# A change to a kernel

A Trainium2 kernel in Tile for eight cores. Each change is traced through the code before it is run; then its result is given, and at the end why.

## The inputs

From the reference program:

~~~python
kernel_name = 'mk_adaln_d1_jaxref_r8_32950c'
~~~

The reference program's inputs, by name, type and shape, before any split over the cores:

~~~text
L0_attn_x: bfloat16 [8, 512, 128]
L0_attn_w_q: bfloat16 [8, 8, 16]
L0_attn_w_k: bfloat16 [8, 8, 16]
L0_attn_w_v: bfloat16 [8, 8, 16]
L0_ffn_gate_w: bfloat16 [128, 32]
L0_ffn_shared_gate_w: bfloat16 [128, 256]
L0_ffn_shared_up_w: bfloat16 [128, 256]
L0_ffn_shared_down_w: bfloat16 [256, 128]
L0_ffn_routed_gate_w: bfloat16 [32, 128, 256]
L0_ffn_routed_up_w: bfloat16 [32, 128, 256]
L0_ffn_routed_down_w: bfloat16 [32, 256, 128]
L0_c: bfloat16 [8, 128]
L0_wmod: bfloat16 [128, 768]
~~~

## The kernel

This version passes the check below. Parts that the changes do not touch are left out, as marked.

~~~python
import contextlib
import itertools
import ml_dtypes
import numpy as np
from concourse import bass, mybir
from concourse.kernels.custom_comms.operand import DstId, remote_transfer
from concourse.libnrt import (
    TRN2_NUM_CORES_PER_NODE,
    PhysicalAddress,
    get_dma_mask_from_physical,
    logical_to_physical_core_id,
)
F32 = mybir.dt.float32
BF16 = mybir.dt.bfloat16
F16 = mybir.dt.float16
ALU = mybir.AluOpType
ACT = mybir.ActivationFunctionType
AX = mybir.AxisListType
GROUPS = [list(range(8))]
T, D, E, FF, NT = 512, 128, 32, 256, 4
C = 32
CAP = C
NX = 2
XB = 1024
CS = C + 1
OFF = 2048
NG = E * C // 128
NODE = TRN2_NUM_CORES_PER_NODE
ALL = ("core_a", "core_b", "hbm")
def input_shard_spec():
    return {"L0_attn_x": (ALL, None, None), "L0_c": (ALL, None)}
PIECES = [(0, range(1, 2)), (0, range(2, 4)), (1, range(1, 2)), (0, range(4, 8)), (1, range(2, 4)), (1, range(4, 8))]
def _phys(arm, rank):
    first = arm.logical - arm.logical % 8
    return logical_to_physical_core_id(first % NODE + rank, arm.node_id_4 & 1, trn_type="TRN2")
def _rank0(arm):
    return arm.pa.phys - arm.pa.phys % 8 + _phys(arm, 0) % 8
def _arrivals(arm, ranks):
    chip = arm.pa.phys - arm.pa.phys % 8
    return sum(get_dma_mask_from_physical(chip + _phys(arm, r) % 8, _rank0(arm)).bit_count() for r in ranks)
def _pack(parts):
    cols, spans, at = [], {}, 0
    for name, a in parts:
        raw = np.ascontiguousarray(a).view(np.uint16).reshape(128, -1)
        spans[name] = (at, at + raw.shape[1])
        at += raw.shape[1]
        cols.append(raw)
    return np.concatenate(cols, axis=1).view(ml_dtypes.bfloat16), spans
# ... lines 49 to 73 left out
    slots = (es[:, None] * CS + np.arange(C)[None, :]).reshape(-1) - OFF
# ... lines 75 to 100 left out
def kernel(tc, ins, outs):
    nc = tc.nc
    V, A, P, S, G = nc.vector, nc.scalar, nc.tensor, nc.sync, nc.gpsimd
# ... lines 104 to 114 left out
    ):
        turn_of = itertools.count()
        def big(shape, dt, name, k=None):
            return PS.tile(shape, dt, name=name, tag=f"big{next(turn_of) % 3 if k is None else k}", bufs=1)
        sm = lambda shape, dt, name: PS.tile(shape, dt, name=name, tag="sm", bufs=2)
        A.preload_act_table_set("natural_log_exp_and_others")
        onesb = K.tile([128, 128], BF16, name="onesb")
        G.memset(onesb[:], 1.0)
        eps = K.tile([128, 1], F32, name="eps")
        G.memset(eps[:], 1e-5)
        past = K.tile([128, 1], F32, name="past")
        G.memset(past[:], 0.0)
        every = [K.tile([128, len(PIECES[n][1]), NT * D // 2], BF16, name=f"every{n}") for n in range(len(PIECES))]
        for e in every:
            G.memset(e[:], 0.0)
        vhs = [K.tile([128, 2, 129], F16, name=f"vh{h}") for h in range(2)]
        for h in range(2):
            G.memset(vhs[h][:, :, 128:129], 1.0)
        x_sb = K.tile([128, NT, D], BF16, name="x_sb")
        S.dma_start(out=x_sb[:], in_=x[0].rearrange("(i p) d -> p i d", p=128))
        c_col = K.tile([128, 1], BF16, name="c_col")
        with nc.allow_non_contiguous_dma("column"):
            S.dma_start(out=c_col[:], in_=c[:, :].rearrange("o d -> d o"))
        wsm = K.tile([8, 3, 128], BF16, name="wsm")
        for n, nm in enumerate("qkv"):
            S.dma_start(out=wsm[:, n, :], in_=ins["L0_attn_w_" + nm][:, :, :].rearrange("q d h -> q (d h)"))
        wmod = K.tile([128, 6 * D], BF16, name="wmod")
        S.dma_start(out=wmod[:], in_=ins["L0_wmod"][:, :])
        cat = K.tile([128, ca_np.shape[1]], BF16, name="cat")
        S.dma_start(out=cat[:], in_=ca_d[:, :])
        rope = K.tile([128, 2, 2, 256], F32, name="rope")
        for h in range(2):
            S.dma_start(out=rope[:, h, :, :], in_=rope_d[h])
        cbt = K.tile([128, cb_np.shape[1]], BF16, name="cbt")
        S.dma_start(out=cbt[:], in_=cb_d[:, :])
        gatew = K.tile([128, E], BF16, name="gatew")
        S.dma_start(out=gatew[:], in_=ins["L0_ffn_gate_w"][:, :])
        cxt = K.tile([128, cx_np.shape[1]], BF16, name="cxt")
        S.dma_start(out=cxt[:], in_=cx_d[:, :])
        sgu = K.tile([128, 2, FF], BF16, name="sgu")
        S.dma_start(out=sgu[:, 0, :], in_=ins["L0_ffn_shared_gate_w"][:, :])
        S.dma_start(out=sgu[:, 1, :], in_=ins["L0_ffn_shared_up_w"][:, :])
        sdn = K.tile([128, 2, D], BF16, name="sdn")
        S.dma_start(out=sdn[:], in_=ins["L0_ffn_shared_down_w"][:, :].rearrange("(j p) d -> p j d", p=128))
        wgu, wdn = [], []
        for g in range(NG):
            gu = K.tile([128, 4, 2, FF], BF16, name=f"wgu{g}")
            dn = K.tile([128, 4, 2, D], BF16, name=f"wdn{g}")
            es = slice(4 * g, 4 * g + 4)
            S.dma_start(out=gu[:, :, 0, :], in_=ins["L0_ffn_routed_gate_w"][es].rearrange("e h f -> h e f"))
            S.dma_start(out=gu[:, :, 1, :], in_=ins["L0_ffn_routed_up_w"][es].rearrange("e h f -> h e f"))
            S.dma_start(out=dn[:], in_=ins["L0_ffn_routed_down_w"][es].rearrange("e (j p) d -> p e j d", j=2))
            wgu.append(gu)
            wdn.append(dn)
        def view(t, spans, name, dt=BF16):
            lo, hi = spans[name]
            ap = t[:, lo:hi]
            return ap if dt == BF16 else ap.bitcast(dt)
        identf, identb, ident16 = view(cat, ca_s, "identf", F32), view(cat, ca_s, "identb"), view(cat, ca_s, "ident16", F16)
        blk, sel = view(cat, ca_s, "blk"), view(cat, ca_s, "sel")
        maskb, tri = view(cbt, cb_s, "mask"), view(cbt, cb_s, "tri")
        cen, e33, iotac = view(cbt, cb_s, "cen", F32), view(cbt, cb_s, "e33", F32), view(cbt, cb_s, "iotac", F32)
        iota_s, ones16 = view(cbt, cb_s, "iotas", F16), view(cbt, cb_s, "ones16", F16)
        ranks_r, ranks_c, before = view(cxt, cx_s, "ranks", F16), view(cxt, cx_s, "ranksc", F32), view(cxt, cx_s, "before", F32)
        ecol, units = view(cxt, cx_s, "ecol", F32), view(cxt, cx_s, "units", F32)
        ALL4 = {mybir.EngineType.PE, mybir.EngineType.DVE, mybir.EngineType.Activation, mybir.EngineType.Pool}
        def moments(src, i, mv):
            st = W.tile([128, 6], F32, name="st")
            V.bn_stats(st[:], src)
            V.bn_aggr(mv[:, i, :], st[:])
        def rstd(out_, var, n):
            lv = W.tile([128, n], F32, name="lv", tag="lv", padded_shape=[128, 2])
            A.activation(lv[:], var, ACT.Ln, bias=eps[:])
            A.activation(out_, lv[:], ACT.Exp, scale=-0.5)
        mv1 = K.tile([128, NT, 2], F32, name="mv1")
        rs1 = K.tile([128, NT], F32, name="rs1")
        ec = K.tile([128, 1], F32, name="ec")
        sg1 = K.tile([128, 1], F32, name="sg1")
        schl = K.tile([128, 2], BF16, name="schl")
        mcol = K.tile([128, 6], F32, name="mcol")
        wb = K.tile([128, 5, 128], BF16, name="wb")
        gcol = K.tile([128, 2], F32, name="gcol")
        rope_t, qT, kT, vhi, vlo = {}, {}, {}, [], []
        t1s = {}
        def affine_in(tp):
            hT = W.tile([128, 256], F32, name="hT")
            A.activation(hT[:], tp[:], ACT.Identity, bias=mcol[:, 0:1], scale=mcol[:, 1:2])
            hh = W.tile([128, 256], BF16, name="hh")
            V.tensor_copy(hh[:], hT[:])
            hl = W.tile([128, 256], BF16, name="hl")
            return hh, hl, hT
        def affine_low(hh, hl, hT):
            V.tensor_tensor(hl[:], hT[:], hh[:], ALU.subtract)
        def project(n, h, hh, hl, _):
            pj = big([128, 2, 256], F32, "pj")
            for s in range(2):
                P.matmul(pj[:, s, :], wb[:, 2 * n + s, :], hh[:], start=True, stop=False)
                P.matmul(pj[:, s, :], wb[:, 2 * n + s, :], hl[:], start=False, stop=True)
            rope_t[n, h] = pj
        def rotate_mul(n, h):
            t1s[n, h] = W.tile([128, 2, 256], F32, name="t1")
            V.tensor_tensor(t1s[n, h][:], rope_t[n, h][:], rope[:, h, :, :], ALU.mult)
        def rotate_add(n, h):
            qt = K.tile([128, 256], F32, name=f"qk{n}{h}")
            (V if n else G).tensor_tensor(qt[:], t1s[n, h][:, 0, :], t1s[n, h][:, 1, :], ALU.add)
            (qT, kT)[n][h] = qt
        def rotate(n, h):
            rotate_mul(n, h)
            rotate_add(n, h)
        def values(hh, hl, _):
            vp = sm([128, 2, 128], F32, "vp")
            for k in range(2):
                ts = slice(128 * k, 128 * k + 128)
                P.matmul(vp[:, k, :], hh[:, ts], wb[:, 4, :], start=True, stop=False)
                P.matmul(vp[:, k, :], hl[:, ts], wb[:, 4, :], start=False, stop=True)
            return vp
        def values_out(h, vp):
            v32 = W.tile([128, 2, 128], F32, name="v32")
            V.tensor_tensor(v32[:], vp[:], ga_r[:].unsqueeze(1).broadcast_to([128, 2, 128]), ALU.mult)
            vh = vhs[h]
            A.copy(vh[:, :, 0:128], v32[:])
            vl = K.tile([128, 2, 128], F16, name=f"vl{h}")
            G.tensor_tensor(vl[:], v32[:], vh[:, :, 0:128], ALU.subtract)
            for k in range(2):
                vhi.append(vh[:, k, :])
                vlo.append(vl[:, k, :])
        def column_pair(col, name):
            c2 = K.tile([128, 2], BF16, name=name + "_c")
            G.tensor_copy(c2[:, 0:1], col)
            G.tensor_tensor(c2[:, 1:2], col, c2[:, 0:1], ALU.subtract)
            cf = K.tile([128, 2], F32, name=name + "_f")
            G.tensor_copy(cf[:], c2[:])
            return cf
        def row_of(cf, name):
            dg = K.tile([128, 2, 128], BF16, name=name + "_d")
            for h in range(2):
                A.mul(dg[:, h, :], identb, cf[:, h : h + 1])
            return dg
        def row_end(dg, name, r_ps):
            for h in range(2):
                P.matmul(r_ps, onesb[:], dg[:, h, :], start=(h == 0), stop=(h == 1))
            r = K.tile([128, 128], F32, name=name)
            A.copy(r[:], r_ps)
            return r
        misc = PS.tile([128, 512], F32, name="misc", tag="xs1", bufs=1)
        idle = PS.tile([128, 512], F32, name="idle", tag="xs0", bufs=1)
        def warm(n, cols=512):
            for _ in range(n):
                P.matmul(idle[:, 0:cols], onesb[:], onesb[:].unsqueeze(1).broadcast_to([128, cols // 128, 128]), start=True, stop=True)
        order = contextlib.ExitStack()
        order.enter_context(tc.manual_schedule(engines=ALL4))
        warm(10)
        A.activation(ec[:], c_col[:], ACT.Exp, scale=-1.0)
        st = [W.tile([128, 6], F32, name="st") for _ in range(NT)]
# ... lines 269 to 272 left out
        aggr(0)
        V.tensor_scalar(ec[:], ec[:], 1.0, None, ALU.add)
        stats(2)
        aggr(1)
        rstd(rs1[:, 0:2], mv1[:, 0:2, 1], 2)
        V.reciprocal(sg1[:], ec[:])
        stats(3)
        aggr(2)
# ... lines 281 to 283 left out
        V.scalar_tensor_tensor(schl[:, 1:2], sg1[:], c_col[:], schl[:, 0:1], ALU.mult, ALU.subtract)
        tp0 = sm([128, 256], F32, "tp")
        tp1 = sm([128, 256], F32, "tp")
        xn = K.tile([128, NT, D], F32, name="xn")
        def xnorm(i, tp):
            V.tensor_scalar(xn[:, i, :], x_sb[:, i, :], mv1[:, i, 0:1], rs1[:, i : i + 1], ALU.subtract, ALU.mult)
            P.transpose(tp[:, 128 * (i % 2) : 128 * (i % 2) + 128], xn[:, i, :], identf)
        wx_ps = big([128, 3, 128], F32, "wx_ps")
        P.matmul(wx_ps[:], sel[0:8, :], wsm[:], start=True, stop=True)
        mcol_ps = big([128, 6], F32, "mcol_ps")
        for i in range(6):
            plus1 = i % 3 == 1
            for h in range(2):
                P.matmul(mcol_ps[:, i : i + 1], wmod[:, 128 * i : 128 * i + 128], schl[:, h : h + 1], start=(h == 0), stop=(h == 1 and not plus1))
            if plus1:
                P.matmul(mcol_ps[:, i : i + 1], identb, onesb[:, 0:1], start=False, stop=True)
        xnorm(0, tp0)
        xnorm(1, tp0)
# ... lines 302 to 306 left out
        for s in range(2):
            G.tensor_copy(dst[:, :, :, s : s + 1], src[:, :, :, 1 - s : 2 - s])
        warm(3)
        xnorm(2, tp1)
        xnorm(3, tp1)
        m = mcol[:, 2:6:3]
        sgn = K.tile([128, 2], F32, name="sgn")
        ab = K.tile([128, 2], F32, name="ab")
        ga_c = K.tile([128, 2], BF16, name="ga_c")
        ga_f = K.tile([128, 2], F32, name="ga_f")
# ... lines 317 to 319 left out
        affine_low(*hid0)
        V.tensor_scalar(ab[:], ab[:], 0.25, None, ALU.max)
        V.tensor_tensor(wb[:, 4, :], wx_ps[:, 2, :], blk, ALU.mult)
        warm(1)
        project(0, 0, *hid0)
        hid1 = affine_in(tp1)
        V.scalar_tensor_tensor(gcol[:], sgn[:], -1.0, ab[:], ALU.add, ALU.mult)
        affine_low(*hid1)
        V.tensor_copy(ga_c[:, 0:1], gcol[:, 0:1])
        project(1, 0, *hid0)
        rotate(0, 0)
        V.tensor_tensor(ga_c[:, 1:2], gcol[:, 0:1], ga_c[:, 0:1], ALU.subtract)
        rotate_mul(1, 0)
        V.tensor_copy(ga_f[:], ga_c[:])
        rotate_add(1, 0)
        ga_d = row_of(ga_f, "ga_r")
        project(0, 1, *hid1)
        project(1, 1, *hid1)
        vp0 = values(*hid0)
        ga_r = row_end(ga_d, "ga_r", misc[:, 320:448])
        gw32 = K.tile([128, E], F32, name="gw32")
        g1 = K.tile([128, E], F32, name="g1")
        sb32 = K.tile([128, 128], F32, name="sb32")
        g20 = K.tile([128, 2, E], F32, name="g20")
        scb = K.tile([128, 2, 128], BF16, name="scb")
        mrow = K.tile([128, 2, 128], F32, name="mrow")
        sb_r, cb_r = mrow[:, 0, :], mrow[:, 1, :]
        def router():
            g2_ps = misc[:, 0:64].rearrange("p (n e) -> p n e", n=2)
            P.matmul(g2_ps[:, 0, :], cen, g1[:], start=True, stop=True)
            P.matmul(g2_ps[:, 1, :], sb32[:], gw32[:], start=True, stop=True)
            A.copy(g20[:], g2_ps)
        def ln2_rows():
            mrow_ps = misc[:, 64:320]
            for h in range(2):
                P.matmul(mrow_ps, scb[:, h, :], wmod[:, 384:640], start=(h == 0), stop=False)
            P.matmul(mrow_ps[:, 128:256], identb, onesb[:], start=False, stop=True)
            A.copy(mrow[:], mrow_ps.rearrange("p (a d) -> p a d", a=2))
        mv2 = K.tile([128, NT, 2], F32, name="mv2")
        rs2 = K.tile([128, NT], F32, name="rs2")
        x1b = K.tile([128, T], BF16, name="x1b")
        h2 = K.tile([128, NT, D], BF16, name="h2")
        hTb = K.tile([128, T], BF16, name="hTb")
        slot = K.tile([128, NT], F32, name="slot")
        score = K.tile([128, NT], F32, name="score")
        oh = K.tile([128, NT, E], BF16, name="oh")
        dgs = K.tile([128, NT, 128], F16, name="dgs")
        xs_ps = [PS.tile([128, 512], F32, name=f"xs_ps{h}", tag=f"xs{h}", bufs=1) for h in range(2)]
        before_silu = []
        sts = {}
        sps, nms, rls, lgss, lmaxs, ess, wss, nmrs = ({} for _ in range(8))
        pes, pTs, yts, zts, x1s, x1Ts, hts, pgs = ({} for _ in range(8))
        def scores(i):
            n = i + 1
            q = qT[i // 2][:, 128 * (i % 2) : 128 * (i % 2) + 128]
            sp = big([128, n * 128], F32, "sp")
            for j in range(0, n, 2):
                w = min(2, n - j) * 128
                last = j + 2 >= n
                P.matmul(sp[:, 128 * j : 128 * j + w], q, kT[j // 2][:, 0:w], start=True, stop=not last)
            P.matmul(sp[:, 128 * i : 128 * n], identb, maskb, start=False, stop=True)
            sps[i] = sp
        def row_max(i):
            nms[i] = W.tile([128, 1], F32, name="nm")
            V.reduce_max(nms[i][:], sps[i][:], axis=AX.X, negate=True)
        def expo(i):
            pe = W.tile([128, (i + 1) * 128], F16, name="pe", tag="pe", padded_shape=[128, 512])
            before_silu.append(A.activation(pe[:], sps[i][:], ACT.Exp, bias=nms[i][:]))
            pes[i] = pe
        def turn_p(i):
            n = i + 1
            if i < 3:
                pt_ps = PS.tile([128, n * 128], F16, name="pt_ps", tag="acc", bufs=1)
            else:
                pt_ps = big([128, n * 128], F16, "pt_ps", 1)
            for j in range(n):
                P.transpose(pt_ps[:, 128 * j : 128 * j + 128], pes[i][:, 128 * j : 128 * j + 128], ident16)
            sps[i] = pt_ps
        def turned_p(i):
            pTs[i] = W.tile([128, (i + 1) * 128], F16, name="pT", tag="pT", padded_shape=[128, 512])
            A.copy(pTs[i][:], sps[i][:])
        def attend(i):
            n, pr, k = i + 1, i // 2, i % 2
            if pr not in yts:
                yts[pr] = sm([128, 2, 129], F32, "yt")
            yt = yts[pr]
            for j in range(n):
                pj = pTs[i][:, 128 * j : 128 * j + 128]
                P.matmul(yt[:, k, :], pj, vhi[j], start=(j == 0), stop=False)
                P.matmul(yt[:, k, 0:128], pj, vlo[j], start=False, stop=(j == n - 1))
        def residual(pr):
            yt = yts[pr]
            zt = zts[pr] = big([128, 512], F32, "zt", 2) if pr else sm([128, 512], F32, "zt")
            rl = W.tile([128, 2], F32, name="rl")
            V.reciprocal(rl[:], yt[:, :, 128])
            x1 = x1s[pr] = W.tile([128, 2, D], F32, name="x1")
            for k in range(2):
                V.scalar_tensor_tensor(x1[:, k, :], yt[:, k, 0:128], rl[:, k : k + 1], x_sb[:, 2 * pr + k, :], ALU.mult, ALU.add)
                P.transpose(zt[:, 128 * k : 128 * k + 128], x1[:, k, :], identf)
        def stats2(pr, k):
            st = sts[pr, k] = W.tile([128, 6], F32, name="st")
            V.bn_stats(st[:], x1s[pr][:, k, :])
        def aggr2(pr, k):
            V.bn_aggr(mv2[:, 2 * pr + k, :], sts[pr, k][:])
        def rstd2(pr):
            rstd(rs2[:, 2 * pr : 2 * pr + 2], mv2[:, 2 * pr : 2 * pr + 2, 1], 2)
        def x1_turned(pr):
            x1Ts[pr] = W.tile([128, 256], F32, name="x1T")
            A.copy(x1Ts[pr][:], zts[pr][:, 0:256])
        def norm_bias(pr):
            ps = slice(2 * pr, 2 * pr + 2)
            nmrs[pr] = W.tile([128, 2], F32, name="nmr")
            V.scalar_tensor_tensor(nmrs[pr][:], mv2[:, ps, 0], -1.0, rs2[:, ps], ALU.mult, ALU.mult)
        def normed(i):
            pr, k = i // 2, i % 2
            ht = W.tile([128, D], BF16, name="ht")
            A.activation(ht[:], x1s[pr][:, k, :], ACT.Identity, bias=nmrs[pr][:, k : k + 1], scale=rs2[:, i : i + 1])
            hm = W.tile([128, D], F32, name="hm")
            G.tensor_tensor(hm[:], ht[:], cb_r, ALU.mult)
            G.tensor_tensor(h2[:, i, :], hm[:], sb_r, ALU.add)
        def logits_mm(pr):
            for k in range(2):
                P.matmul(zts[pr][:, 256 + 32 * k : 288 + 32 * k], x1Ts[pr][:, 128 * k : 128 * k + 128], g20[:, 0, :], start=True, stop=True)
        def logits(pr):
            lgs = lgss[pr] = W.tile([128, 2, E], F32, name="lgs")
            for k in range(2):
                lg = zts[pr][:, 256 + 32 * k : 288 + 32 * k]
                V.scalar_tensor_tensor(lgs[:, k, :], lg, rs2[:, 2 * pr + k : 2 * pr + k + 1], g20[:, 1, :], ALU.mult, ALU.add)
        def logit_max(pr):
            lmaxs[pr] = W.tile([128, 2], F32, name="lmax")
            V.tensor_reduce(lmaxs[pr][:], lgss[pr][:], AX.X, ALU.max)
        def chosen(pr):
            V.tensor_tensor(oh[:, 2 * pr : 2 * pr + 2, :], lgss[pr][:], lmaxs[pr][:].unsqueeze(2).broadcast_to([128, 2, E]), ALU.is_equal)
        def score_exp(pr):
            ess[pr] = W.tile([128, 2], F32, name="es_")
            before_silu.append(A.activation(ess[pr][:], lmaxs[pr][:], ACT.Exp, scale=-1.0))
        def score_add(pr):
            V.tensor_scalar(ess[pr][:], ess[pr][:], 1.0, None, ALU.add)
        def score_end(pr):
            V.reciprocal(score[:, 2 * pr : 2 * pr + 2], ess[pr][:])
        def ranks(pr):
            cum, ps = zts[pr][:, 320:384], slice(2 * pr, 2 * pr + 2)
            P.matmul(cum, tri, oh[:, ps, :].rearrange("p i e -> p (i e)"), start=True, stop=False)
            P.matmul(cum[:, E : 2 * E], onesb[:], oh[:, 2 * pr, :], start=False, stop=(pr == 0))
            for j in range(2 * pr):
                P.matmul(cum, onesb[:], oh[:, j : j + 1, :].broadcast_to([128, 2, E]), start=False, stop=(j == 2 * pr - 1))
        def slot_base(pr):
            ws = wss[pr] = W.tile([128, 2, E], F32, name="ws")
            e33b = e33.unsqueeze(1).broadcast_to([128, 2, E])
            V.scalar_tensor_tensor(ws[:], oh[:, 2 * pr : 2 * pr + 2, :], -float(OFF), e33b, ALU.mult, ALU.add)
        def slot_sum(pr):
            us = wss[pr, 1] = W.tile([128, 2, E], F32, name="us")
            cum = zts[pr][:, 320:384].rearrange("p (i e) -> p i e", i=2)
            V.scalar_tensor_tensor(us[:], cum, float(C), wss[pr][:], ALU.min, ALU.add)
        def slots(pr):
            V.tensor_reduce(slot[:, 2 * pr : 2 * pr + 2], wss[pr, 1][:], AX.X, ALU.min)
        def build(i, hs):
            pg = W.tile([128, 512 * len(hs)], BF16, name="pg", tag=f"pg{len(hs)}", bufs=3)
            lo = 512 * hs[0]
            V.tensor_scalar(pg[:], iota_s[:, lo : lo + 512 * len(hs)], slot[:, i : i + 1], score[:, i : i + 1], ALU.is_equal, ALU.mult)
            for h in hs:
                pgs[i, h] = pg[:, 512 * h - lo : 512 * h - lo + 512]
        def turn_h(pr):
            ht_ps = zts[pr][:, 384:512].bitcast(BF16)
            for k in range(2):
                P.transpose(ht_ps[:, 128 * k : 128 * k + 128], h2[:, 2 * pr + k, :], identb)
        def h_turned(pr):
            A.copy(hTb[:, 256 * pr : 256 * pr + 256], zts[pr][:, 384:512].bitcast(BF16))
        def x1_low(pr):
            G.tensor_copy(x1b[:, 256 * pr : 256 * pr + 256], x1Ts[pr][:])
        def gather(i, h):
            P.matmul(xs_ps[h][:], h2[:, i, :], pgs[i, h], start=(i == 0), stop=(i == NT - 1))
        def slot_diag(i):
            G.tensor_scalar(dgs[:, i, :], ident16, slot[:, i : i + 1], None, ALU.mult)
        gps, ups, acts = {}, {}, {}
        def shared_up(j, h):
            cs = slice(256 * h, 256 * h + 256)
            if j not in gps:
                gps[j] = big([128, T], F32, "gp", 2 * j)
                ups[j] = big([128, T], F32, "up", 1) if j == 0 else sm([128, T], F32, "up1")
            P.matmul(gps[j][:, cs], sgu[:, 0, 128 * j : 128 * j + 128], hTb[:, cs], start=True, stop=True)
            P.matmul(ups[j][:, cs], sgu[:, 1, 128 * j : 128 * j + 128], hTb[:, cs], start=True, stop=True)
        def shared_silu(j):
            sg = W.tile([128, T], BF16, name="sgl")
            A.activation(sg[:], gps[j][:], ACT.Silu)
            gps[j] = sg
        def shared_mul(j):
            at = W.tile([128, T], BF16, name="at")
            V.tensor_tensor(at[:], ups[j][:], gps[j][:], ALU.mult)
            acts[j] = at
        def shared_down(j):
            for i in range(NT):
                P.matmul(acc[:, i, :], acts[j][:, i::4], sdn[:, j, :], start=False, stop=False, skip_group_check=True)
        xsT = K.tile([128, E * C], BF16, name="xsT")
        srow_sb = K.tile([128, T], F16, name="srow_sb")
        gus, sgs, avs, ogs, ptgs, dps = ({} for _ in range(6))
        def up_gate(g):
            bank = (3, 0, 1, 2)[g % 4]
            shape = [128, 2, 2, 128]
            gu = big(shape, F32, "gu", bank) if bank < 3 else PS.tile(shape, F32, name="gu", tag="xs0", bufs=1)
            for j in range(4):
                xe = xsT[:, 128 * g + 32 * j : 128 * g + 32 * j + 32]
                for n in range(2):
                    for f in range(2):
                        P.matmul(gu[:, n, f, 32 * j : 32 * j + 32], wgu[g][:, j, n, 128 * f : 128 * f + 128], xe, start=True, stop=True)
            gus[g] = gu
        def silu(g):
            sgs[g] = W.tile([128, 2, 128], BF16, name="sgr")
            A.activation(sgs[g][:], gus[g][:, 0, :, :], ACT.Silu)
        def gated(g):
            avs[g] = W.tile([128, 2, 128], BF16, name="av")
            V.tensor_tensor(avs[g][:], gus[g][:, 1, :, :], sgs[g][:], ALU.mult)
        def down(g):
            if g % 2 == 0:
                dps[g // 2] = PS.tile([128, 3, D], F32, name="dp", tag="xs1", bufs=1)
            dp = dps[g // 2]
            for j in range(4):
                for f in range(2):
                    P.matmul(dp[32 * j : 32 * j + 32, g % 2, :], avs[g][:, f, 32 * j : 32 * j + 32], wdn[g][:, j, f, :], start=(f == 0), stop=(f == 1))
        def down_out(g):
            og = W.tile([128, 2, D], BF16, name="og")
            A.copy(og[:], dps[g // 2][:, 0:2, :])
            for k in range(2):
                ogs[g + k] = og[:, k, :]
        def spread(g, eng=V):
            ptg = W.tile([128, T], BF16, name="ptg", bufs=NG)
            eng.tensor_scalar(ptg[:], srow_sb[:], iotac[:, g : g + 1], None, ALU.is_equal)
            ptgs[g] = ptg
        def scatter(g):
            for i in range(NT):
                P.matmul(acc[:, i, :], ptgs[g][:, i::4], ogs[g], start=False, stop=(g == NG - 1), skip_group_check=True)
        X = {}
        def second_count():
            cn = PS.tile([128, 512], F32, name="cn", tag="acc", bufs=1)
            X["cn"] = cn
            cum4 = cn[:, 0 : NT * E].rearrange("p (i e) -> p i e", i=NT)
            P.matmul(cum4, tri, oh[:], start=True, stop=False, skip_group_check=True)
            for j in range(NT - 1):
                P.matmul(
                    cum4[:, j + 1 :, :], onesb[:], oh[:, j : j + 1, :].broadcast_to([128, NT - 1 - j, E]), start=False, stop=False, skip_group_check=True
                )
            for i in range(NT):
                P.matmul(cn[0:E, 128:129], oh[:, i, :], onesb[:, 0:1], start=False, stop=(i == NT - 1), skip_group_check=True)
            A.copy(cnt[:], cn[0:E, 128:129])
            G.tensor_scalar(over[:], cnt[:], float(CAP), None, ALU.is_gt)
            left = X["left"] = K.tile([E, 1], F32, name="left")
            G.tensor_scalar(left[:], cnt[:], float(2 * CAP), float(NX), ALU.is_gt, ALU.mult)
            before_silu.append(A.copy(cumS[:], cn[:, 0 : NT * E]))
        def second_number():
            cn = X["cn"]
            P.matmul(cn[:, 160 : 160 + E], over[:].broadcast_to([E, 128]), before[0:E, :], start=False, stop=True, skip_group_check=True)
            P.matmul(cn[0:E, 192:193], before[0:E, :], over[:], start=False, stop=True, skip_group_check=True)
        def second_numbered():
            cn, left = X["cn"], X["left"]
            nb = K.tile([E, 1], F32, name="nb")
            A.copy(nb[:], cn[0:E, 192:193])
            nrow = K.tile([128, E], F32, name="nrow")
            A.mul(nrow[:], cn[:, 160 : 160 + E], float(XB))
            pick = X["pick"] = K.tile([E, NX], F32, name="pick")
            G.tensor_scalar(pick[:], units[0:E, :], nb[:], over[:], ALU.is_equal, ALU.mult)
            G.tensor_tensor(left[:], left[:], nb[:], ALU.add)
            G.tensor_scalar(left[:], left[:], float(NX), over[:], ALU.is_ge, ALU.mult)
            key = X["key"] = K.tile([128, NT, E], F32, name="key")
            G.tensor_tensor(key[:], cumS[:].rearrange("p (i e) -> p i e", i=NT), nrow[:].unsqueeze(1).broadcast_to([128, NT, E]), ALU.add)
            G.tensor_tensor(key[:], key[:], oh[:], ALU.mult)
        def second_ids():
            cn = X["cn"]
            P.matmul(cn[0:1, 200 : 200 + NX], ecol[0:E, :], X["pick"][:], start=False, stop=True, skip_group_check=True)
            P.matmul(cn[0:1, 200 + NX : 201 + NX], cnt[:], X["left"][:], start=False, stop=True, skip_group_check=True)
        def second_load():
            V.tensor_copy(ids[:], X["cn"][0:1, 200 : 201 + NX])
            ev = [S.value_load(ids[0:1, u : u + 1], min_val=0, max_val=E - 1) for u in range(NX)]
            for n, nm in enumerate(("gate", "up")):
                for u in range(NX):
                    src = ins[f"L0_ffn_routed_{nm}_w"][bass.ds(ev[u], 1), :, :]
                    S.dma_start(out=xgu[:, u : u + 1, n, :], in_=src.rearrange("e h f -> h e f"))
            for u in range(NX):
                src = ins["L0_ffn_routed_down_w"][bass.ds(ev[u], 1), :, :]
                S.dma_start(out=xdn[:, u : u + 1, :, :], in_=src.rearrange("e (j p) d -> p e j d", j=2))
        def second_codes():
            code = X["code"] = K.tile([128, NT], F32, name="code")
            V.tensor_reduce(code[:], X["key"][:], AX.X, ALU.add)
        def second_match():
            rr = ranks_r.unsqueeze(1).broadcast_to([128, NT, NX * C])
            V.tensor_tensor(eqx[:], rr, X["code"][:].unsqueeze(2).broadcast_to([128, NT, NX * C]), ALU.is_equal)
            pgx = X["pgx"] = K.tile([128, NT, NX * C], BF16, name="pgx")
            G.tensor_tensor(pgx[:], eqx[:], score[:].unsqueeze(2).broadcast_to([128, NT, NX * C]), ALU.mult)
        def second_gather():
            xe = sm([128, 512], F32, "xe")
            xp, ep = xe[:, 0 : NX * C], xe[0 : NX * C, 128 : 128 + T // 2].bitcast(BF16)
            for i in range(NT):
                P.matmul(xp, h2[:, i, :], X["pgx"][:, i, :], start=(i == 0), stop=(i == NT - 1))
            for i in range(NT):
                P.transpose(ep[:, 128 * i : 128 * i + 128], eqx[:, i, :], identb)
            xx = X["xx"] = K.tile([128, NX * C], BF16, name="xx")
            A.copy(xx[:], xp)
            X["pt"] = K.tile([NX * C, T], BF16, name="ptx")
            A.copy(X["pt"][:], ep)
        def second_up():
            gu = X["gu"] = big([128, 2, 2, NX * C], F32, "gu", 0)
            for u in range(NX):
                for n in range(2):
                    for f in range(2):
                        P.matmul(
                            gu[:, n, f, C * u : C * u + C], xgu[:, u, n, 128 * f : 128 * f + 128], X["xx"][:, C * u : C * u + C], start=True, stop=True
                        )
        def second_act():
            X["sg"] = W.tile([128, 2, NX * C], BF16, name="sgx")
            A.activation(X["sg"][:], X["gu"][:, 0, :, :], ACT.Silu)
        def second_gated():
            sg = X["sg"]
            av = X["av"] = K.tile([128, 2, NX * C], BF16, name="avx")
            V.tensor_tensor(av[:], X["gu"][:, 1, :, :], sg[:], ALU.mult)
        def second_down():
            dp = dps[NG // 2 - 1]
            for u in range(NX):
                for f in range(2):
                    P.matmul(dp[C * u : C * u + C, 2, :], X["av"][:, f, C * u : C * u + C], xdn[:, u, f, :], start=(f == 0), stop=(f == 1))
        def second_out():
            X["og"] = K.tile([NX * C, D], BF16, name="ogx")
            V.tensor_copy(X["og"][:], dps[NG // 2 - 1][0 : NX * C, 2, :])
        def second_scatter():
            for i in range(NT):
                P.matmul(acc[:, i, :], X["pt"][:, i::4], X["og"][:], start=False, stop=False, skip_group_check=True)
        cumS = K.tile([128, NT * E], F32, name="cumS")
        cnt = K.tile([E, 1], F32, name="cnt")
        over = K.tile([E, 1], F32, name="over")
        ids = K.tile([1, NX + 1], mybir.dt.int32, name="ids")
        eqx = K.tile([128, NT, NX * C], BF16, name="eqx")
        xgu = K.tile([128, NX, 2, FF], BF16, name="xgu")
        xdn = K.tile([128, NX, 2, D], BF16, name="xdn")
        G.tensor_copy(gw32[:], gatew[:])
        G.tensor_copy(sb32[:], mcol[:, 3:4].broadcast_to([128, 128]))
        G.tensor_copy(scb[:], schl[:].unsqueeze(2).broadcast_to([128, 2, 128]))
        ln2_rows()
        rotate(0, 1)
        V.tensor_scalar(g1[:], gatew[:], mcol[:, 4:5], None, ALU.mult)
        scores(0)
        row_max(0)
        expo(0)
        router()
        rotate(1, 1)
        scores(1)
        vp1 = values(*hid1)
        turn_p(0)
        row_max(1)
        expo(1)
        values_out(0, vp0)
        turned_p(0)
        scores(3)
        values_out(1, vp1)
        row_max(3)
# ... lines 672 to 686 left out
        x1_turned(0)
        x1_low(0)
        for k in range(2):
            stats2(0, k)
        for k in range(2):
            aggr2(0, k)
        rstd2(0)
        norm_bias(0)
        logits_mm(0)
        residual(1)
        logits(0)
        normed(0)
        normed(1)
        x1_turned(1)
        stats2(1, 0)
        logit_max(0)
        score_exp(0)
        stats2(1, 1)
        chosen(0)
        aggr2(1, 0)
        aggr2(1, 1)
        rstd2(1)
        logits_mm(1)
        ranks(0)
        slot_base(0)
        slot_sum(0)
        slots(0)
        score_add(0)
        norm_bias(1)
        score_end(0)
        logits(1)
        normed(2)
        normed(3)
        logit_max(1)
        score_exp(1)
        build(0, (0, 1))
        chosen(1)
        ranks(1)
        for h in range(2):
            gather(0, h)
        slot_base(1)
        score_add(1)
        build(1, (0, 1))
        slot_sum(1)
        score_end(1)
        slots(1)
        turn_h(0)
        h_turned(0)
        for h in range(2):
            gather(1, h)
        x1_low(1)
        second_count()
        turn_h(1)
        h_turned(1)
        slot_diag(0)
        slot_diag(1)
        dcol = K.tile([128, 1], BF16, name="dcol")
        with nc.allow_low_precision("1/gb; its own reciprocal replaces gb"):
            V.reciprocal(dcol[:], gcol[:, 1:2])
        gbd = K.tile([128, 1], F32, name="gbd")
        V.reciprocal(gbd[:], dcol[:])
        dcolf = K.tile([128, 1], F32, name="dcolf")
        G.tensor_copy(dcolf[:], dcol[:])
        dd = K.tile([128, 128], BF16, name="dd")
        G.tensor_scalar(dd[:], identb, dcolf[:], None, ALU.mult)
        gb_f = column_pair(gbd[:], "gbd_r")
        gb_d = row_of(gb_f, "gbd_r")
        silu_set = A.preload_act_table(ACT.Silu)
        for e in before_silu:
            tc.add_manual_dep(
                silu_set.ins, e.ins.name, mybir.DependencyInfo(mybir.DependencyClass.NoSync, mybir.DependencyReason.DATA), reason="table after exp"
            )
        for h in range(2):
            shared_up(0, h)
            shared_up(1, h)
        slot_diag(2)
        slot_diag(3)
        build(2, (0, 1))
        build(3, (0,))
        build(3, (1,))
        gather(2, 0)
        gather(2, 1)
        gather(3, 0)
        second_number()
        gather(3, 1)
        gbd_r = row_end(gb_d, "gbd_r", sm([128, 128], F32, "gbd_ps")[:])
        A.copy(xsT[:, 0:256], xs_ps[0][:, 0:256])
        V.tensor_copy(xsT[:, 256:512], xs_ps[0][:, 256:512])
        up_gate(0)
        shared_silu(0)
        second_numbered()
        V.tensor_copy(xsT[:, 768:1024], xs_ps[1][:, 256:512])
        A.copy(xsT[:, 512:768], xs_ps[1][:, 0:256])
        up_gate(1)
        shared_mul(0)
        srow = sm([128, NT, 128], F32, "srow")
        for i in range(NT):
            P.matmul(srow[:, i, :], ones16, dgs[:, i, :], start=True, stop=True)
        silu(0)
        silu(1)
        shared_silu(1)
        gated(0)
        second_ids()
        up_gate(2)
        second_load()
        second_codes()
        gated(1)
        silu(2)
        A.copy(srow_sb[:], srow[:].rearrange("p i t -> p (i t)"))
        second_match()
        up_gate(3)
        acc = PS.tile([128, NT, 128], F32, name="acc_ps", tag="acc", bufs=1)
        for i in range(NT):
            P.matmul(acc[:, i, :], x1b[:, i::4], dd[:], start=(i == 0), stop=False, skip_group_check=True)
        up_gate(4)
        down(0)
        down(1)
        silu(3)
        down_out(0)
        silu(4)
        spread(0)
        gated(2)
        gated(3)
        spread(1)
        spread(3, G)
        up_gate(5)
        shared_down(0)
        second_gather()
        silu(5)
        gated(4)
        shared_mul(1)
        gated(5)
        down(2)
        down(3)
        down_out(2)
        scatter(0)
        scatter(1)
        up_gate(6)
        up_gate(7)
        spread(5, G)
        spread(2)
        spread(4)
        silu(6)
        silu(7)
        shared_down(1)
        down(4)
        down(5)
        down_out(4)
        scatter(2)
        scatter(3)
        second_up()
        second_act()
        gated(6)
        gated(7)
        spread(6)
        second_gated()
        spread(7, G)
        scatter(4)
        scatter(5)
        down(6)
        down(7)
        second_down()
        down_out(6)
        second_out()
        scatter(6)
        second_scatter()
        scatter(7)
        order.close()
        unserved = nc.values_load(ids[0:1, NX : NX + 1], min_val=0, max_val=T)
        with tc.For_i(CAP, unserved, CAP):
            base = K.tile([128, NT, E], F32, name="base")
            V.scalar_tensor_tensor(base[:], oh[:], -float(OFF), e33.unsqueeze(1).broadcast_to([128, NT, E]), ALU.mult, ALU.add)
            base1 = K.tile([128, NT], F32, name="base1")
            V.tensor_reduce(base1[:], base[:], AX.X, ALU.min)
            V.tensor_tensor(base[:], cumS[:].rearrange("p (i e) -> p i e", i=NT), oh[:], ALU.mult)
            rank_ = K.tile([128, NT], F32, name="rank_")
            V.tensor_reduce(rank_[:], base[:], AX.X, ALU.add)
            served = K.tile([128, NT], F32, name="served")
            V.tensor_reduce(served[:], eqx[:], AX.X, ALU.max)
            V.scalar_tensor_tensor(rank_[:], served[:], float(OFF), rank_[:], ALU.mult, ALU.add)
            V.tensor_scalar(past[:], past[:], float(CAP), None, ALU.add)
            V.tensor_scalar(rank_[:], rank_[:], past[:], None, ALU.subtract)
            late = W.tile([128, NT], F32, name="late")
            V.tensor_scalar(late[:], rank_[:], 0.0, None, ALU.is_ge)
            t = W.tile([128, NT], F32, name="late_t")
            V.scalar_tensor_tensor(t[:], rank_[:], -float(C), late[:], ALU.add, ALU.mult)
            V.tensor_scalar(t[:], t[:], 0.0, float(C), ALU.min, ALU.add)
            V.tensor_tensor(slot[:], t[:], base1[:], ALU.add)
            for i in range(NT):
                xs = [PS.tile([128, 512], F32, name=f"xs_ps{h}", tag=f"xs{h}", bufs=1) for h in range(2)] if i == 0 else xs
                for h in range(2):
                    build(i, (h,))
                    P.matmul(xs[h][:], h2[:, i, :], pgs[i, h], start=(i == 0), stop=(i == NT - 1))
                slot_diag(i)
            for h in range(2):
                A.copy(xsT[:, 512 * h : 512 * h + 512], xs[h][:])
            srow2 = sm([128, NT, 128], F32, "srow")
            for i in range(NT):
                P.matmul(srow2[:, i, :], ones16, dgs[:, i, :], start=True, stop=True)
            A.copy(srow_sb[:], srow2[:].rearrange("p i t -> p (i t)"))
            for g in range(0, NG, 2):
                for k in (g, g + 1):
                    up_gate(k)
                    silu(k)
                    gated(k)
                    spread(k)
                    down(k)
                down_out(g)
                scatter(g)
                scatter(g + 1)
        HD = NT * D // 2
        mine = [K.tile([128, HD], BF16, name=f"mine{h}") for h in range(2)]
        for h in range(2):
            V.tensor_tensor(
                mine[h][:].rearrange("p (i d) -> p i d", i=2), acc[:, 2 * h : 2 * h + 2, :], gbd_r[:].unsqueeze(1).broadcast_to([128, 2, 128]), ALU.mult
            )
        with tc.collective(replica_groups=GROUPS, shared_outs=[e[:] for e in every], sems=len(PIECES)) as cc:
            for arm in tc.SwitchCoreId([mybir.EngineType.Pool], n=4 * NODE):
                rank = arm.logical % 8
                dst = _rank0(arm)
# ... lines 907 to 933 left out
~~~

## The check

Each version is built for the chip and then run in the instruction-level simulator with its race detector on. The run must end, and the outputs must be finite and agree with the reference within bounds. A version can fail by a data race, a semaphore race, a deadlock, NaN or inf, wrong values, a read of memory that it has not written, or a refusal by the build. The simulator fills memory that was never written with NaN and refuses most reads of bytes that still belong to an earlier tile. Tile gives a tile its slot at its first write; tiles of one tag take their slots in the order in which the code first writes them, while other ready work may be reordered; a deadlock over slots is found when the kernel is built.

## Change 1, to the kernel above

~~~diff
--- before.py
+++ after.py
@@ -336,7 +336,7 @@
         project(0, 1, *hid1)
         project(1, 1, *hid1)
         vp0 = values(*hid0)
-        ga_r = row_end(ga_d, "ga_r", misc[:, 320:448])
+        ga_r = row_end(ga_d, "ga_r", PS.tile([128, 128], F32, name="ga_ps", tag="acc", bufs=1)[:])
         gw32 = K.tile([128, E], F32, name="gw32")
         g1 = K.tile([128, E], F32, name="g1")
         sb32 = K.tile([128, 128], F32, name="sb32")
@@ -348,13 +348,13 @@
             g2_ps = misc[:, 0:64].rearrange("p (n e) -> p n e", n=2)
             P.matmul(g2_ps[:, 0, :], cen, g1[:], start=True, stop=True)
             P.matmul(g2_ps[:, 1, :], sb32[:], gw32[:], start=True, stop=True)
-            A.copy(g20[:], g2_ps)
-        def ln2_rows():
             mrow_ps = misc[:, 64:320]
             for h in range(2):
                 P.matmul(mrow_ps, scb[:, h, :], wmod[:, 384:640], start=(h == 0), stop=False)
             P.matmul(mrow_ps[:, 128:256], identb, onesb[:], start=False, stop=True)
-            A.copy(mrow[:], mrow_ps.rearrange("p (a d) -> p a d", a=2))
+        def router_out():
+            A.copy(g20[:], misc[:, 0:64].rearrange("p (n e) -> p n e", n=2))
+            A.copy(mrow[:], misc[:, 64:320].rearrange("p (a d) -> p a d", a=2))
         mv2 = K.tile([128, NT, 2], F32, name="mv2")
         rs2 = K.tile([128, NT], F32, name="rs2")
         x1b = K.tile([128, T], BF16, name="x1b")
@@ -489,14 +489,17 @@
             G.tensor_copy(x1b[:, 256 * pr : 256 * pr + 256], x1Ts[pr][:])
         def gather(i, h):
             P.matmul(xs_ps[h][:], h2[:, i, :], pgs[i, h], start=(i == 0), stop=(i == NT - 1))
-        def slot_diag(i):
-            G.tensor_scalar(dgs[:, i, :], ident16, slot[:, i : i + 1], None, ALU.mult)
+        def slot_diag(i, eng=G):
+            if eng is A:
+                A.mul(dgs[:, i, :], ident16, slot[:, i : i + 1])
+            else:
+                eng.tensor_scalar(dgs[:, i, :], ident16, slot[:, i : i + 1], None, ALU.mult)
         gps, ups, acts = {}, {}, {}
         def shared_up(j, h):
             cs = slice(256 * h, 256 * h + 256)
             if j not in gps:
-                gps[j] = big([128, T], F32, "gp", 2 * j)
-                ups[j] = big([128, T], F32, "up", 1) if j == 0 else sm([128, T], F32, "up1")
+                gps[j] = sm([128, T], F32, "gp1") if j else big([128, T], F32, "gp0", 0)
+                ups[j] = sm([128, T], F32, "up1") if j else big([128, T], F32, "up0", 1)
             P.matmul(gps[j][:, cs], sgu[:, 0, 128 * j : 128 * j + 128], hTb[:, cs], start=True, stop=True)
             P.matmul(ups[j][:, cs], sgu[:, 1, 128 * j : 128 * j + 128], hTb[:, cs], start=True, stop=True)
         def shared_silu(j):
@@ -514,7 +517,7 @@
         srow_sb = K.tile([128, T], F16, name="srow_sb")
         gus, sgs, avs, ogs, ptgs, dps = ({} for _ in range(6))
         def up_gate(g):
-            bank = (3, 0, 1, 2)[g % 4]
+            bank = (3, 2, 0, 1)[g % 4]
             shape = [128, 2, 2, 128]
             gu = big(shape, F32, "gu", bank) if bank < 3 else PS.tile(shape, F32, name="gu", tag="xs0", bufs=1)
             for j in range(4):
@@ -616,7 +619,7 @@
             X["pt"] = K.tile([NX * C, T], BF16, name="ptx")
             A.copy(X["pt"][:], ep)
         def second_up():
-            gu = X["gu"] = big([128, 2, 2, NX * C], F32, "gu", 0)
+            gu = X["gu"] = PS.tile([128, 2, 2, NX * C], F32, name="gu", tag="xs0", bufs=1)
             for u in range(NX):
                 for n in range(2):
                     for f in range(2):
@@ -651,17 +654,17 @@
         G.tensor_copy(gw32[:], gatew[:])
         G.tensor_copy(sb32[:], mcol[:, 3:4].broadcast_to([128, 128]))
         G.tensor_copy(scb[:], schl[:].unsqueeze(2).broadcast_to([128, 2, 128]))
-        ln2_rows()
         rotate(0, 1)
         V.tensor_scalar(g1[:], gatew[:], mcol[:, 4:5], None, ALU.mult)
         scores(0)
         row_max(0)
         expo(0)
-        router()
         rotate(1, 1)
         scores(1)
         vp1 = values(*hid1)
         turn_p(0)
+        router()
+        router_out()
         row_max(1)
         expo(1)
         values_out(0, vp0)
@@ -692,12 +695,24 @@
             aggr2(0, k)
         rstd2(0)
         norm_bias(0)
+        dcol = K.tile([128, 1], BF16, name="dcol")
+        with nc.allow_low_precision("1/gb; its own reciprocal replaces gb"):
+            V.reciprocal(dcol[:], gcol[:, 1:2])
+        gbd = K.tile([128, 1], F32, name="gbd")
+        V.reciprocal(gbd[:], dcol[:])
         logits_mm(0)
+        warm(2)
         residual(1)
+        warm(2)
         logits(0)
         normed(0)
         normed(1)
         x1_turned(1)
+        dcolf = K.tile([128, 1], F32, name="dcolf")
+        G.tensor_copy(dcolf[:], dcol[:])
+        dd = K.tile([128, 128], BF16, name="dd")
+        G.tensor_scalar(dd[:], identb, dcolf[:], None, ALU.mult)
+        gb_f = column_pair(gbd[:], "gbd_r")
         stats2(1, 0)
         logit_max(0)
         score_exp(0)
@@ -708,6 +723,7 @@
         rstd2(1)
         logits_mm(1)
         ranks(0)
+        warm(4)
         slot_base(0)
         slot_sum(0)
         slots(0)
@@ -719,135 +735,126 @@
         normed(3)
         logit_max(1)
         score_exp(1)
+        silu_set = A.preload_act_table(ACT.Silu)
+        for e in before_silu:
+            tc.add_manual_dep(
+                silu_set.ins, e.ins.name, mybir.DependencyInfo(mybir.DependencyClass.NoSync, mybir.DependencyReason.DATA), reason="table after exp"
+            )
+        gb_d = row_of(gb_f, "gbd_r")
         build(0, (0, 1))
         chosen(1)
         ranks(1)
-        for h in range(2):
-            gather(0, h)
         slot_base(1)
         score_add(1)
         build(1, (0, 1))
+        for h in range(2):
+            gather(0, h)
         slot_sum(1)
         score_end(1)
         slots(1)
         turn_h(0)
         h_turned(0)
+        second_count()
         for h in range(2):
             gather(1, h)
-        x1_low(1)
-        second_count()
-        turn_h(1)
-        h_turned(1)
+        shared_up(0, 0)
+        slot_diag(2, A)
+        slot_diag(3, A)
         slot_diag(0)
         slot_diag(1)
-        dcol = K.tile([128, 1], BF16, name="dcol")
-        with nc.allow_low_precision("1/gb; its own reciprocal replaces gb"):
-            V.reciprocal(dcol[:], gcol[:, 1:2])
-        gbd = K.tile([128, 1], F32, name="gbd")
-        V.reciprocal(gbd[:], dcol[:])
-        dcolf = K.tile([128, 1], F32, name="dcolf")
-        G.tensor_copy(dcolf[:], dcol[:])
-        dd = K.tile([128, 128], BF16, name="dd")
-        G.tensor_scalar(dd[:], identb, dcolf[:], None, ALU.mult)
-        gb_f = column_pair(gbd[:], "gbd_r")
-        gb_d = row_of(gb_f, "gbd_r")
-        silu_set = A.preload_act_table(ACT.Silu)
-        for e in before_silu:
-            tc.add_manual_dep(
-                silu_set.ins, e.ins.name, mybir.DependencyInfo(mybir.DependencyClass.NoSync, mybir.DependencyReason.DATA), reason="table after exp"
-            )
-        for h in range(2):
-            shared_up(0, h)
-            shared_up(1, h)
-        slot_diag(2)
-        slot_diag(3)
         build(2, (0, 1))
         build(3, (0,))
         build(3, (1,))
         gather(2, 0)
         gather(2, 1)
+        turn_h(1)
+        h_turned(1)
         gather(3, 0)
+        gather(3, 1)
         second_number()
-        gather(3, 1)
-        gbd_r = row_end(gb_d, "gbd_r", sm([128, 128], F32, "gbd_ps")[:])
         A.copy(xsT[:, 0:256], xs_ps[0][:, 0:256])
         V.tensor_copy(xsT[:, 256:512], xs_ps[0][:, 256:512])
+        shared_up(0, 1)
         up_gate(0)
-        shared_silu(0)
+        A.copy(xsT[:, 512:768], xs_ps[1][:, 0:256])
+        V.tensor_copy(xsT[:, 768:1024], xs_ps[1][:, 256:512])
         second_numbered()
-        V.tensor_copy(xsT[:, 768:1024], xs_ps[1][:, 256:512])
-        A.copy(xsT[:, 512:768], xs_ps[1][:, 0:256])
         up_gate(1)
-        shared_mul(0)
         srow = sm([128, NT, 128], F32, "srow")
         for i in range(NT):
             P.matmul(srow[:, i, :], ones16, dgs[:, i, :], start=True, stop=True)
+        gbd_r = row_end(gb_d, "gbd_r", X["cn"][:, 256:384])
         silu(0)
+        shared_silu(0)
         silu(1)
-        shared_silu(1)
         gated(0)
+        up_gate(2)
+        shared_up(1, 0)
+        shared_up(1, 1)
         second_ids()
-        up_gate(2)
         second_load()
-        second_codes()
         gated(1)
+        A.copy(srow_sb[:], srow[:].rearrange("p i t -> p (i t)"))
         silu(2)
-        A.copy(srow_sb[:], srow[:].rearrange("p i t -> p (i t)"))
-        second_match()
+        shared_mul(0)
         up_gate(3)
+        down(0)
+        down(1)
+        gated(2)
+        silu(3)
+        x1_low(1)
+        spread(0)
+        down_out(0)
+        spread(1)
         acc = PS.tile([128, NT, 128], F32, name="acc_ps", tag="acc", bufs=1)
         for i in range(NT):
             P.matmul(acc[:, i, :], x1b[:, i::4], dd[:], start=(i == 0), stop=False, skip_group_check=True)
         up_gate(4)
-        down(0)
-        down(1)
-        silu(3)
-        down_out(0)
+        shared_down(0)
+        shared_silu(1)
+        gated(3)
+        second_codes()
+        second_match()
+        spread(3, G)
         silu(4)
-        spread(0)
-        gated(2)
-        gated(3)
-        spread(1)
-        spread(3, G)
         up_gate(5)
-        shared_down(0)
-        second_gather()
-        silu(5)
-        gated(4)
-        shared_mul(1)
-        gated(5)
+        scatter(0)
+        scatter(1)
         down(2)
         down(3)
         down_out(2)
-        scatter(0)
-        scatter(1)
+        gated(4)
+        silu(5)
+        shared_mul(1)
+        gated(5)
         up_gate(6)
+        second_gather()
+        silu(6)
+        spread(2)
         up_gate(7)
-        spread(5, G)
-        spread(2)
-        spread(4)
-        silu(6)
-        silu(7)
         shared_down(1)
+        scatter(2)
         down(4)
         down(5)
+        gated(6)
+        silu(7)
         down_out(4)
-        scatter(2)
+        spread(5, G)
         scatter(3)
+        gated(7)
         second_up()
         second_act()
-        gated(6)
-        gated(7)
+        spread(4)
         spread(6)
         second_gated()
-        spread(7, G)
-        scatter(4)
-        scatter(5)
+        spread(7)
         down(6)
         down(7)
+        down_out(6)
+        scatter(4)
         second_down()
-        down_out(6)
         second_out()
+        scatter(5)
         scatter(6)
         second_scatter()
         scatter(7)
~~~

### Trace

1. The hunks, in order.
 - `ga_r`: the row matmul moves from `misc[:, 320:448]` (tag xs1) to a new tile `ga_ps`, tag acc.
 - `router`/`ln2_rows`: the matmuls merge into `router`, and the copies to `g20` and `mrow` go to `router_out`. All use `misc`.
 - `slot_diag` gains `eng`, with an `A.mul` form.
 - `shared_up`: j=1 uses two sm tiles (`gp1`, `up1`); j=0 stays on big0 and big1.
 - `up_gate` banks become (xs0, big2, big0, big1); `second_up` goes from big0 to xs0.
 - `router` is called after `turn_p(0)`.
 - The `dcol`/`gbd`/`dd`/`gb_f` chain moves up, and `warm(2)`, `warm(2)`, `warm(4)` are added on `idle` (tag xs0).
 - `silu_set` and `gb_d` move up. `gbd_r` lands in `X["cn"][:, 256:384]` instead of an sm tile.
 - The tail is reordered; `spread(7)` moves to V; `down_out(6)` precedes `second_down`.

2. Tag acc, in first-write order: `ga_ps`, `pt_ps` for i<3, `cn`, `acc`. `ga_ps` is read once, by `A.copy(r[:], r_ps)`. The first `pt_ps` comes in `turn_p(0)`, later on PE; A's copy waits only on `ga_d` and that matmul. `cn` is last read by the `gbd_r` copy and by `V.tensor_copy(ids[:], ...)`; both precede the first write of `acc`. Each tenant leaves before the next.

3. `misc` and the written-bits. `router` writes columns 0:32 and 32:64, each with start and stop, then 64:320 with start at h=0, accumulation at h=1, and the identity term on the upper 128. A start clears bits and not data (the Trainium skill, PSUM), so columns 0:64 keep their sums until `router_out`. Inputs: `gw32`, `sb32` and `scb` come from G and `g1` from V, all written earlier in the code. The outputs `g20` and `mrow` are first needed in `logits_mm(0)` and `normed(0)`, both later. Could A stall in a cycle? `router_out` waits on PE `router`, which sits behind `turn_p(0)`; that waits on `expo(0)`, ahead of `router_out` on A. No cycle.

4. Tags xs0 and xs1. Is `idle` still written after its successor? The last warm follows `ranks(0)`; `xs_ps[0]` is first written by `gather(0, 0)`, after `ranks(1)` and `build(1, ...)`. `misc` ends at `router_out`, before `gather(0, 1)`. The `xs_ps` tile() calls come earlier, but a slot is taken at first write. No overlap.

5. `gbd_r` in `cn` is the riskiest place: its h=0 matmul has `start=True`, which clears the bits of the whole bank. Does that break an open sum there?
 - `second_count` has finished columns 0:128 and 128, and A has copies of them queued before.
 - `second_number` writes 160:192 and 192 with one matmul each, before `gbd_r` on PE. `second_numbered` reads them on A, also earlier in the code, so the same-bank dependency orders those reads first.
 - `second_ids` comes after, with `start=False` on columns 200:202 and 202:203. The bits are clear there, so each single matmul overwrites, as needed.
 - Between h=0 and h=1 of `gbd_r` no other matmul goes into this bank, so 256:384 sums both halves.
 The start therefore destroys no sum. `row_end` lacks `skip_group_check`, but its own pair opens with start and closes with stop; the earlier unclosed columns were written with the check skipped.

6. Banks of `up_gate`, trip by trip.
 - g=0, xs0: `xs_ps[0]` is freed by the A and V copies to `xsT`.
 - g=1, big2: `zts[1]` was placed on big2 by `residual(1)`; its last reader, `h_turned(1)`, comes earlier.
 - g=2, big0: `gp0`, freed by `shared_silu(0)`, earlier.
 - g=3, big1: `up0`, freed by `shared_mul(0)`, directly before.
 - g=4 needs `gated(0)`, g=5 `gated(1)`, g=6 `gated(2)`, g=7 `gated(3)`; `second_up` needs `gated(4)`. All are written earlier.

7. Tag sm, two slots. Before `srow`, the holders `yts[1]` (ended by `residual(1)`) and `zts[0]` (ended by `h_turned(0)`) are gone. `srow` and `gp1` take both slots; `up1`, in `shared_up(1, 0)`, must wait for `A.copy(srow_sb[:], ...)`, which the code writes later. Is this a slot deadlock? Ahead of that copy A holds the `gbd_r` copy, `silu(0)`, `shared_silu(0)` and `silu(1)`. They need PE work up to `up_gate(1)`, `shared_up(0, 1)` and the `gbd_r` matmuls, all ahead of `shared_up(1, 0)`. Even if `silu(1)` had to wait on `gated(0)`, that precedes the `ids` copy on V. The copy needs nothing behind the blocked PE instruction, so PE resumes. `xe` then needs a slot freed by `shared_silu(1)` or `shared_mul(1)`, both before `second_gather`. It resolves.

8. `silu_set` placement. The last Exp is `score_exp(1)`, just ahead on A; both `rstd2` calls are earlier. After it come Copy-type operations and Silu. The Trainium skill's ScalarE page says cheap functions such as copy and identity are in every set. The `cumS` copy joins `before_silu` after the loop has run and loses its edge, but it is only a copy.

9. `A.mul(dgs[:, i, :], ident16, slot[:, i : i + 1])`: SBUF to SBUF, with an F32 per-partition scale, the operand form `row_of` uses. Slot values are integers of magnitude up to about 2048, exact in F16. `slots(1)` has written columns 2 and 3 before, and all four diagonals precede `srow`. The loop's calls keep G.

10. The moved chain: `gcol` is written well before `dcol`; `dd` is read only at `acc`; `gb_f` from G precedes `gb_d` on A. `x1_low(1)` precedes the `x1b[:, i::4]` matmuls.

11. Tail order. `scatter(g)` for g=0..7 each follows its `spread(g)` and its pair's `down_out`. `down(2)` follows `down_out(0)`, `down(4)` follows `down_out(2)`, `down(6)` follows `down_out(4)`. W's default depth is left out, but for `og`, `down_out(4)` follows scatters 0 and 1 and `down_out(6)` follows 2 and 3, so two buffers suffice. For `av`, at most two groups are outstanding, fewer than before. `second_gather` follows `second_match`, and `shared_down(1)` follows `shared_mul(1)`.

12. `down_out(6)` before `second_down`: A reads columns 0:2 of `dp`, then PE starts in column 2 of the same bank. Tile serialises two engines on one bank within a tensor, so there is no collision; `second_out` reads column 2 afterwards. `second_scatter` still precedes the closing `scatter(7)`.

13. Weighing: no fault was found. The riskiest new access is the `gbd_r` start in `cn`, closed by `second_ids` being single overwriting matmuls after `second_number` is complete. Next is `up1` waiting on the `srow` copy, closed by A's queue order. The forecast is a pass; the remaining doubt is the builder's handling of that slot wait, and the accumulation-group check in `cn`.

Verdict before the run: it passes the check (chance of passing: 86 in 100).

### Result

The version passed the check.

## Why change 1 passed

A near version deadlocked:

~~~text
concourse.bass_interp.DeadlockException: Deadlock detected!
Tile gp_629 (needed by I-631, InstMatmult from kernel.py::503) is waiting for a slot of tag 'big2' of pool 'ps' (bufs=1); all of that tag's slots are held by zt_502.
If the tiles on a line above must be live at the same time, raise bufs= for their tag or give some of them another tag.
Core 0, ins I-632, InstMatmult from kernel.py::504 deadlocked waiting for instruction I-631, InstMatmult from kernel.py::503 to start in instruction I-632
Core 0, ins I-643, InstMatmult from kernel.py::491 deadlocked waiting for instruction I-632, InstMatmult from kernel.py::504 to start in instruction I-643
[cut]
~~~

From that version to this one:

~~~diff
--- before.py
+++ after.py
@@ -499,6 +499,6 @@
             cs = slice(256 * h, 256 * h + 256)
             if j not in gps:
-                gps[j] = big([128, T], F32, "gp", 2 * j)
-                ups[j] = big([128, T], F32, "up", 1) if j == 0 else sm([128, T], F32, "up1")
+                gps[j] = sm([128, T], F32, "gp1") if j else big([128, T], F32, "gp0", 0)
+                ups[j] = sm([128, T], F32, "up1") if j else big([128, T], F32, "up0", 1)
             P.matmul(gps[j][:, cs], sgu[:, 0, 128 * j : 128 * j + 128], hTb[:, cs], start=True, stop=True)
             P.matmul(ups[j][:, cs], sgu[:, 1, 128 * j : 128 * j + 128], hTb[:, cs], start=True, stop=True)
@@ -518,5 +518,5 @@
         gus, sgs, avs, ogs, ptgs, dps = ({} for _ in range(6))
         def up_gate(g):
-            bank = (3, 0, 1, 2)[g % 4]
+            bank = (3, 2, 0, 1)[g % 4]
             shape = [128, 2, 2, 128]
             gu = big(shape, F32, "gu", bank) if bank < 3 else PS.tile(shape, F32, name="gu", tag="xs0", bufs=1)
@@ -620,5 +620,5 @@
             A.copy(X["pt"][:], ep)
         def second_up():
-            gu = X["gu"] = big([128, 2, 2, NX * C], F32, "gu", 0)
+            gu = X["gu"] = PS.tile([128, 2, 2, NX * C], F32, name="gu", tag="xs0", bufs=1)
             for u in range(NX):
                 for n in range(2):
@@ -759,5 +759,4 @@
             gather(1, h)
         shared_up(0, 0)
-        shared_up(1, 0)
         slot_diag(2, A)
         slot_diag(3, A)
@@ -777,5 +776,4 @@
         V.tensor_copy(xsT[:, 256:512], xs_ps[0][:, 256:512])
         shared_up(0, 1)
-        shared_up(1, 1)
         up_gate(0)
         A.copy(xsT[:, 512:768], xs_ps[1][:, 0:256])
@@ -792,4 +790,6 @@
         gated(0)
         up_gate(2)
+        shared_up(1, 0)
+        shared_up(1, 1)
         second_ids()
         second_load()
~~~

The easiest break was a slot cycle in the second half of the shared FFN. Its `gps[1]` and `ups[1]` are PSUM tiles first written on the in-order PE queue, between tiles whose release needs work on the same queue.

The near version put `gps[1]` on `2 * j`, that is `big2`, and called `shared_up(1, 0)` straight after `shared_up(0, 0)`. `big2` was held by `zt_502`, the `zts[1]` of `residual(1)`. That tile is released only after `turn_h(1)` and `h_turned(1)`, and `turn_h(1)` stands later on PE. The message shows the chain: `gp_629` (I-631) waits for `big2`, I-632 waits for I-631, and I-643, a gather, waits behind them.

This version uses `sm([128, T], F32, "gp1")` and calls `shared_up(1, 0)` after `up_gate(2)`. The late call matters too. With `gp1` and `up1` early in both `sm` slots, `srow` would wait for `shared_silu(1)`, which stands on A behind the `srow_sb` copy (not run). Now `srow` comes first, and `up1` waits for `A.copy(srow_sb[:], ...)`, whose predecessors on A need no PE work behind `up1`.

The deciding rule, one slot per live tile at its first write with PE in code order, comes from the message and the code.

On a chip. No chip run of this version is shown, and a pass in the simulator leaves that open.

The trace in hindsight. The forecast was right. Step 7 decided it: it found the wait of `up1` for the `srow` copy and followed A's queue to show that nothing ahead of that copy needs PE work behind the blocked matmul. Step 6 covered `big2`, with `zts[1]` last read by `h_turned(1)` before `up_gate(1)` takes the bank.

Recounted, columns 160:192, 200:202 and 202:203, the bank rotation, and at most two `av` groups outstanding all agree with the code.

Step 11 rested in part on W's left-out depth, and step 9 on the left-out contents of `e33`. The result settles step 13's doubts about the slot wait and the group check in `cn`, for the build and simulator only.

To carry over. When a change moves the first write of a single-slot or two-slot PSUM tile earlier on PE, find the instruction that releases the slot's present holder and check that neither it nor anything it needs stands behind that write on the same queue.
